# A change to a kernel

A Trainium2 kernel in raw Bass. Each change is traced through the code before it is run; then its result is given, and at the end why.

## The inputs

From the reference program:

~~~python
kernel_name = 'mk_hybrid_d2_jaxref_r8_86ac23'
~~~

The reference program's inputs, by name, type and shape:

~~~text
L0_attn_a_x: float32 [4, 512, 128]
L0_attn_a_Wq: float32 [1024, 128]
L0_attn_a_Wk: float32 [1024, 128]
L0_attn_a_Wv: float32 [1024, 128]
L0_attn_a_Wg: float32 [8, 128]
L0_attn_a_bg: float32 [8]
L0_attn_a_Wo: float32 [128, 1024]
L0_attn_a_qk_gain: float32 []
L0_attn_b_norm1_w: float32 [128]
L0_attn_b_norm2_w: float32 [128]
L0_attn_b_g_wq: float32 [128, 128]
L0_attn_b_g_kv_down: float32 [128, 32]
L0_attn_b_g_k_up: float32 [32, 32]
L0_attn_b_g_v_up: float32 [32, 32]
L0_attn_b_g_wo: float32 [128, 128]
L0_attn_b_l_wq: float32 [128, 128]
L0_attn_b_l_wk: float32 [128, 32]
L0_attn_b_l_wv: float32 [128, 32]
L0_attn_b_l_wo: float32 [128, 128]
L0_ffn_wqkv: float32 [2, 128, 1536]
L0_ffn_q_scale: float32 [2, 64]
L0_ffn_k_scale: float32 [2, 64]
L0_ffn_wo: float32 [2, 512, 128]
L0_ffn_ln_g: float32 [2, 128]
L0_ffn_ln_b: float32 [2, 128]
L0_ffn_w1: float32 [2, 128, 682]
L0_ffn_b1: float32 [2, 682]
L0_ffn_w2: float32 [2, 341, 128]
L0_ffn_b2: float32 [2, 128]
L1_attn_a_Wq: float32 [128, 128]
L1_attn_a_Wk: float32 [128, 128]
L1_attn_a_Wv: float32 [128, 128]
L1_attn_a_Wfc: float32 [128, 128]
L1_attn_b_ln_gamma: float32 [128]
L1_attn_b_ln_beta: float32 [128]
L1_attn_b_q_gamma: float32 [64]
L1_attn_b_k_gamma: float32 [64]
L1_attn_b_w_q: float32 [128, 128]
L1_attn_b_w_k: float32 [128, 128]
L1_attn_b_w_v: float32 [128, 128]
L1_attn_b_w_o: float32 [128, 128]
L1_attn_b_b_o: float32 [128]
L1_ffn_Ws: float32 [8, 128]
L1_ffn_bs: float32 [8]
L1_ffn_W1: float32 [8, 128, 128]
L1_ffn_b1: float32 [8, 128]
L1_ffn_W2: float32 [8, 128, 128]
L1_ffn_b2: float32 [8, 128]
~~~

## The kernel

This version passes the check below. Parts that the changes do not touch are left out, as marked.

~~~python
from contextlib import ExitStack
import numpy as np
import concourse.bass as bass
from concourse import mybir
STAGES = 8
ALU = mybir.AluOpType
ACT = mybir.ActivationFunctionType
F32 = mybir.dt.float32
U32 = mybir.dt.uint32
AX = mybir.AxisListType.X
P = 128
PAIR = 8
NP = 2
NB = 4
S = 512
NT = S // P
D = 128
HA, CH = 8, 64
HEADS = NB * HA
HF, DF = 8, 64
WIN = 64
TILES = 32
GROUPS = 8
# ... lines 24 to 26 left out
NG, NR, HD = 4, 4, 8
HB = NG * NR
# ... lines 29 to 33 left out
def constants():
# ... lines 35 to 49 left out
    t["rows"] = ((p[:, None] % 32) // HD == np.arange(NR)[None, :]) * 1.0
# ... lines 51 to 62 left out
    both = lambda a: np.concatenate([a, a], 1)
# ... lines 64 to 67 left out
    for name, b in (("g", 1e6), ("l", 1e4)):
        iv = (f(1) / np.power(f(b), np.arange(0, HD, 2, dtype=f) / f(HD))).astype(f)
        fq = (pos[:, None] * iv[None, :]).astype(f).astype(np.float64)
        pairs = lambda a, b: np.stack([a, b], 2).reshape(S, HD)
# ... lines 72 to 89 left out
def program(nc, x_in, w_in, c_in, r_in, out, scratch, c_at):
# ... lines 91 to 93 left out
    with ExitStack() as ctx:
        def sb(name, shape, dt=F32):
            return ctx.enter_context(nc.sbuf_tensor(name, shape, dt))
# ... lines 97 to 107 left out
        ps = ctx.enter_context(nc.psum_tensor("ps", [P, 8, 512], F32))
# ... lines 109 to 137 left out
        a_rn = carve(2 * 8).rearrange("p (z n) -> p z n", z=2)
# ... lines 139 to 165 left out
        b_qr = carve(4 * 160).rearrange("p (j h d) -> p j h d", j=NT, h=20)
        b_t = [carve(4 * 160).rearrange("p (j h d) -> p j h d", j=NT, h=20) for _ in range(2)]
        b_kr = carve(512).rearrange("p (j g r d) -> p j g r d", j=NT, g=NG, r=NR)
        b_qT = carve(2 * 512).rearrange("p (k t) -> p k t", k=2)
        b_kT = carve(2 * 2048).rearrange("p (k r t) -> p k r t", k=2, r=NR)
        b_os = carve(512).rearrange("p (j g r d) -> p j g r d", j=NT, g=NG, r=NR)
        b_oT = carve(512)
        b_oR = carve(4 * 512).rearrange("p (r t) -> p r t", r=NR)
        b_p = carve(2 * 4 * 1280).rearrange("p (z g t) -> p z g t", z=2, g=NG)
        b_vx = carve(2 * NT * P).rearrange("p (k j g d) -> p k j g d", k=2, j=NT, g=NG)
        b_ri = sb("b_ri", [P, NR, NT, NG])
# ... lines 177 to 181 left out
        c_prod = carve(2 * 2048).rearrange("p (z d n) -> p z d n", z=2, d=HD)
        c_mix = carve(2 * 2048).rearrange("p (z n) -> p z n", z=2)
        c_e = carve(2 * 256).rearrange("p (z h t) -> p z h t", z=2, h=HB)
# ... lines 185 to 187 left out
        c_sums = sb("c_sums", [P, 2, HB])
# ... lines 189 to 216 left out
        names = """lent0 lent1 lent2 lent3 ln_out pow_in pow_out dve_step act_step stage_end
            a_zero a_xT_ps a_xT a_gate_ps a_gate_in a_decay a_gsum a_spans a_gamma a_qk a_sq a_ss a_rn a_qn a_kn a_qt a_qT
            a_kt a_kT a_s a_st a_max a_exp a_raw a_sum a_p a_pt a_pT a_cross a_y a_add a_v a_vin a_wT_ps a_wT a_vo_ps a_vo
            b_zero b_xT_ps b_hT b_kvw_ps b_kvw_in b_kvq b_ss b_rn b_qn b_rt b_rope b_kr b_tps b_qT_in b_kT_in b_kT_last
# ... lines 221 to 230 left out
        batch_go = ctx.enter_context(nc.semaphore("batch_go"))
        batch_done = ctx.enter_context(nc.semaphore("batch_done"))
# ... lines 233 to 247 left out
        gs = type("GSems", (), {n: ctx.enter_context(nc.semaphore("g_" + n)) for n in g_names})
# ... lines 249 to 257 left out
        def chain(eng, sem, count):
            def after(ins):
                ins.then_inc(sem, 1)
                eng.wait_ge(sem, count.next())
            return after
        def stage_done(eng, k):
            eng.drain().then_inc(s.stage_end, 1)
# ... lines 265 to 271 left out
        def _(pe):
# ... lines 273 to 398 left out
            def prepare(k, i):
                glob, lo = k < NB, 4 if k else 0
                if i == 0:
# ... lines 402 to 406 left out
                    if k == 0:
                        pe.wait_ge(gs.rq, TILES)
                        pe.wait_ge(gs.rk, TILES)
# ... lines 410 to 412 left out
                elif i == 2:
                    pe.wait_ge(s.b_hT, k + 1)
                    pe.wait_ge(s.b_kvw_in, 1)
                    need(pe, s.b_kT_last, 2 * k)
# ... lines 417 to 423 left out
                elif i == 12:
                    pe.wait_ge(s.b_rope, k + 1)
                    pe.wait_ge(s.b_qn, k + 1)
                    transposes(lo, lambda j: b_qr[:, j, 0:HB, :].rearrange("p h d -> p (h d)"))
                    pe.wait_ge(s.b_kr, k + 1)
                    transposes(lo + 1, lambda j: b_kr[:, j].rearrange("p g r d -> p (g r d)")).then_inc(s.b_tps, 1)
            def windows(F):
                n0, m0 = TILES * F, GROUPS * F
                pe.wait_ge(gs.zero, F + 1)
# ... lines 433 to 513 left out
                def turn_y(g, t):
                    need(pe, gs.oin, n0 + tiles_by(t - 2))
                    need(pe, gs.hin, m0 + g)
                    if g < NB:
                        pe.wait_ge(gs.ln, 2 * NB * F + NB + g + 1)
# ... lines 519 to 546 left out
                for t in range(-4, TILES + 9):
# ... lines 548 to 574 left out
                    for i in {34: (0,), 35: (2,), 38: (12,)}.get(t, ()) if F == 0 else ():
                        prepare(0, i)
            def small_heads():
                unit = lambda U: (U // NR, U % NR, U < 16)
                def scores(U, j, gp):
                    k, r, glob = unit(U)
                    st = 8 * U + 2 * j + gp
                    if j == 0 and gp == 0:
                        pe.wait_ge(s.b_qT_in, k + 1)
                        pe.wait_ge(s.b_kT_in if r < 2 else s.b_kT_last, 2 * k + r % 2 + 1)
# ... lines 585 to 590 left out
                    last.then_inc(s.b_s, 1)
                def values(U, j):
                    k, r, glob = unit(U)
                    if j == 0:
                        need(pe, s.b_div, U - 1)
                        need(pe, s.b_add, k if U % 2 else 0)
                    pe.wait_ge(s.b_mask_v if j % 2 else s.b_mask_p, 2 * U + j // 2 + 1)
                    n, at = small_width(glob, j), small_at(glob, j)
                    for g in range(NG):
                        rows = slice(32 * g, 32 * g + 32)
                        last = mm(ps[rows, 6 + U % 2, j * P:j * P + n], b_vx[:, k % 2, j, g, :],
                                  b_p[:, U % 2, g, at:at + n], start=j == 0, stop=True, skip_group_check=True)
                    if j == NT - 1:
                        last.then_inc(s.b_pv, 1)
                def finish(U, j):
                    V = U - 2
                    if j == 1 and 0 <= V < 32:
                        pe.wait_ge(s.b_o_in, V + 1)
                        transposes(6 + V % 2, lambda i: b_oR[:, V % NR, i * P:(i + 1) * P]).then_inc(s.b_rT, 1)
                    k = (U - 5) // NR
                    if U % NR == 1 and 0 <= k < 2 * NB:
                        if j == 2:
                            pe.wait_ge(s.b_div, NR * k + 4)
                            transposes(7, lambda i: b_os[:, i].rearrange("p g r d -> p (g r d)"))\
                                .then_inc(s.b_oT_ps, 1)
                        elif j == 3:
                            pe.wait_ge(s.b_oT_in, k + 1)
                            for i in range(NT):
                                last = mm(ps[:, 7, i * P:(i + 1) * P], b_oT[:, i * P:(i + 1) * P],
# ... lines 620 to 625 stand in the diff
                            scores(U, j, 0)
                            scores(U, j, 1)
                        finish(U, j)
                        if U < 28:
                            prepare(U // NR + 1, NR * (U % NR) + j)
                        if 1 <= U <= 32:
                            values(U - 1, j)
            def head_attention():
                def project(u):
                    z, j = u // NT, u % NT
                    pe.wait_ge(s.c_xT, z + 1)
                    pe.wait_ge(s.c_w, 1)
                    need(pe, s.c_prod, u - 1)
                    mm(ps[:, u % 2, 0:384], c_xT[:, z % 2, j * P:(j + 1) * P], c_w, start=True, stop=True)\
                        .then_inc(s.c_qkv, 1)
                def sum_products(u):
                    pe.wait_ge(s.c_prod, u + 1)
                    need(pe, s.c_shift, u - 1)
                    for d in range(HD):
                        last = mm(ps[:, 2 + u % 2, 0:256], ident, c_prod[:, u % 2, d, :], start=d == 0, stop=d == HD - 1)
                    last.then_inc(s.c_s, 1)
                def turn_x(z):
                    pe.wait_ge(gs.ln, 4 * NB + z + 1)
                    need(pe, s.c_xT, z)
                    transposes(4, lambda j: Y[:, NT * z + j, :]).then_inc(s.c_xT_ps, 1)
                def turn_sums(z):
                    pe.wait_ge(s.c_os, NT * z + NT)
                    need(pe, s.c_oT, z)
                    transposes(5, lambda j: c_os[:, z % 2, j, :]).then_inc(s.c_oT_ps, 1)
# ... lines 655 to 812 left out
                        pe.wait_ge(s.m_exp if k else s.c_shift, TT)
                    need(pe, es.e_acc_in, (n - 1) * k + q - 1)
                    for j in range(NT):
                        last = mm(ps[:, down_banks[k][q % 2], j * P:(j + 1) * P], e_h[:, q % 2, j * P:(j + 1) * P],
                                  W("e_w2", 128 * e, 128 * e + 128), start=True, stop=True)
                    last.then_inc(es.e_down, 1)
                for q in range(n + 1):
                    if q < n:
                        up(q)
                    if q:
                        down(q - 1)
                    if k == 0 and q == 6:
                        turn_sums(NB - 1)
                    if k == 0 and q == 7:
                        rows_out(NB - 1)
                    for c in range(1, NB):
                        if q == turned_at[c]:
                            turn_routed_x(k, c)
                        elif q == turned_at[c] + 1:
                            logits(k, c)
                        elif q == turned_at[c] + 5:
                            turn_scaled_x(k, c)
                        elif q == turned_at[c] + 6:
                            ranks(k, c)
            pe.wait_ge(s_loaded, 32)
            linear_attention()
            pe.drain().then_inc(batch_done, 1)
            if STAGES >= 2:
                pe.wait_ge(s_rest, 16)
# ... lines 842 to 850 stand in the diff
            if STAGES >= 4:
                pe.wait_ge(batch_go, 4)
                pe.sem_inc(batch_seen, 1)
                windows(1)
                pe.drain().then_inc(batch_done, 1)
            if STAGES >= 5:
                pe.wait_ge(batch_go, 5)
                pe.sem_inc(batch_seen, 1)
                head_attention()
            if STAGES >= 7:
                pe.wait_ge(batch_go, 6)
                pe.sem_inc(batch_seen, 1)
                full_attention()
        @block.scalar
        def _(act):
            steps_done = Count()
            after = chain(act, s.act_step, steps_done)
            copy = lambda o, i: act.activation(o, i, ACT.Copy)
            def linear_attention():
                def keep_x(z):
                    act.wait_ge(s.a_xT_ps, z + 1)
                    copy(a_xT[:, z, :], ps[:, 7 - z % 2, :]).then_inc(s.a_xT, 1)
                def log_gates():
                    act.wait_ge(s.a_gate_in, 1)
                    after(act.activation(a_gate, a_gate, ACT.Exp, scale=-1.0))
                    act.activation(a_gate, a_gate, ACT.Ln, bias=1.0).then_inc(s.a_decay, 1)
                def decays():
                    act.wait_ge(s.a_spans, 1)
                    for k, n in ((0, 3), (2, 2), (4, 1)):
# ... lines 880 to 950 left out
            def prepare(k, i):
# ... lines 952 to 966 left out
                elif i == 14:
                    act.wait_ge(s.b_kT_in, 2 * k + 2)
                    for r in range(2, NR):
                        act.activation(b_kT[:, k % 2, r, :], ps[:, lo + 1, :], ACT.Copy, scale=C("rows", r, r + 1))\
                            .then_inc(s.b_kT_last, 1)
            def windows(F):
                n0, m0 = TILES * F, GROUPS * F
# ... lines 974 to 1038 left out
                for t in range(-4, TILES + 9):
# ... lines 1040 to 1063 left out
                    for i in {34: (1,), 36: (6,), 39: (13, 14)}.get(t, ()) if F == 0 else ():
                        prepare(0, i)
            def small_heads():
                def finish(U, j):
                    k = (U - 5) // NR
                    if U % NR == 1 and 0 <= k < 2 * NB and j == 2:
# ... lines 1070 to 1072 left out
                for U in range(34):
                    k, glob = U // NR, U < 16
                    for j in range(NT):
                        if U < 32:
                            for gp in range(2):
# ... lines 1078 to 1082 left out
                                act.activation(b_p[:, U % 2, 2 * gp:2 * gp + 2, at:at + n], ps[:, b:b + 2, 0:n],
                                               ACT.Exp, scale=float(HD) ** -0.5).then_inc(s.b_exp, 1)
                        finish(U, j)
                        if U < 28:
                            prepare(k + 1, NR * (U % NR) + j)
            def head_attention():
# ... lines 1089 to 1098 left out
                def exps(u):
                    act.wait_ge(s.c_shift, u + 1)
                    act.activation(c_e[:, u % 2], c_e[:, u % 2], ACT.Exp, scale=float(HD) ** -0.5).then_inc(s.c_exp, 1)
                copy(c_w[:, 0:256].rearrange("p (b d h) -> p b d h", b=2, h=HB),
                     W("c_qkv", 0, 256).rearrange("p (b h d) -> p b d h", b=2, h=HB))
# ... lines 1104 to 1208 left out
            def keep_scaled_x(k, c):
                act.wait_ge(es.e_xsT_ps, NB * k + c + 1)
                copy(e_xs[:, c, :], ps[:, front_bank[k], :]).then_inc(es.e_xsT_in, 1)
            def experts(k, keep_sums=None):
                n = E * NB
                for q in range(n):
                    act.wait_ge(es.e_up, n * k + q + 1)
                    need(act, es.e_down, n * k + q - 1)
                    act.activation(e_h[:, q % 2, :], ps[:, up_banks[k][q % 2], :], ACT.Relu,
                                   bias=W("e_b1", q % E, q % E + 1)).then_inc(es.e_relu, 1)
                    if k == 0 and q == 4:
                        norm_routed(0, 2)
                    if k == 0 and q == 6:
                        keep_sums(NB - 1)
                    if q == (11 if k == 0 else 4):
                        norm_routed(k, 3)
                    for c in range(1, NB):
                        if q == turned_at[c]:
                            keep_routed_x(k, c)
                        elif q == turned_at[c] + 2:
                            exps_routed(k, c)
                        elif q == turned_at[c] + 5:
                            keep_scaled_x(k, c)
            linear_attention()
            act.drain().then_inc(batch_done, 1)
            if STAGES >= 2:
                act.wait_ge(s_rest, 16)
                act.wait_ge(batch_go, 2)
# ... lines 1237 to 1245 stand in the diff
            if STAGES >= 4:
                act.wait_ge(batch_go, 4)
                act.sem_inc(batch_seen, 1)
                windows(1)
                act.drain().then_inc(batch_done, 1)
            if STAGES >= 5:
                act.wait_ge(batch_go, 5)
                act.sem_inc(batch_seen, 1)
                steps_done.n = 0
                head_attention()
            if STAGES >= 7:
                act.wait_ge(batch_go, 6)
                act.sem_inc(batch_seen, 1)
                steps_done.n = 0
                full_attention()
        @block.vector
        def _(dve):
            steps_done, asked, stepped, rooted = Count(), Count(), Count(), Count()
            def after(ins, windowed=False):
                ins.then_inc(gs.dve_step if windowed else s.dve_step, 1)
                count = stepped if windowed else steps_done
                dve.wait_ge(gs.dve_step if windowed else s.dve_step, count.next())
            tt, ts, stt = dve.tensor_tensor, dve.tensor_scalar, dve.scalar_tensor_tensor
            def root(n, ins):
                ins.then_inc(s.pow_in, 1)
                asked.next()
            def rooted_in():
                dve.wait_ge(s.pow_out, asked.n)
# ... lines 1274 to 1285 left out
            def wide(ap, shape, axis):
                return ap.unsqueeze(axis).broadcast_to(shape)
# ... lines 1288 to 1309 left out
            def linear_attention():
# ... lines 1311 to 1340 left out
                def maxima(n):
# ... lines 1342 to 1344 left out
                    for j in range(NT):
                        ins = dve.tensor_tensor_reduce(a_sc[:, j, :], ps[:, 3, j * P:(j + 1) * P], C("mask_a"),
                                                       -float(P) ** -0.5, 3e38, ALU.add, ALU.min,
                                                       nma[:, c + j:c + j + 1])
                    ins.then_inc(s.a_max, 1)
# ... lines 1350 to 1358 left out
                def cross(n):
# ... lines 1360 to 1363 left out
                    for i in range(NT - 1):
                        k = 2 * (NT - 1 - i)
                        ins = tt(a_mt[:, n % 2, i, P:P + CH * k].rearrange("p (k t) -> p k t", t=CH),
                                 cross_ps(i).rearrange("p (k t) -> p k t", t=CH),
                                 wide(a_dec[:, 0:k, i, z, h], [P, k, CH], 2), ALU.mult)
                    ins.then_inc(s.a_cross, 1)
# ... lines 1370 to 1394 left out
                for t in range(-2, HEADS + 2):
# ... lines 1396 to 1409 left out
                    if 8 <= t < 16:
                        ins = rotary(t // 4 - 2, t % 4)
                        if t == 15:
                            ins.then_inc(s_tabs, 1)
# ... lines 1414 to 1422 left out
            def prepare(k, i):
# ... lines 1424 to 1436 left out
                    after(ts(b_ms[:, :], b_rs[:, 80:84], EPS6, None, ALU.mult))
                elif i == 3:
                    dve.wait_ge(s.b_kvq, k + 1)
                    if k == 0:
                        dve.wait_ge(gs.pv, TILES)
                    dve.tensor_copy(b_qk[:, :, 0:HB, :], q.rearrange("p j (h d) -> p j h d", h=HB))
                    after(dve.tensor_copy(b_qk[:, :, HB:20, :], kv[:, :, 0:32].rearrange("p j (h d) -> p j h d", h=NG)))
                    after(tt(b_sq[:, :, :], b_qk.rearrange("p j h d -> p j (h d)"),
                             b_qk.rearrange("p j h d -> p j (h d)"), ALU.mult))
                elif i == 4:
                    ss = b_rs[:, 0:80]
                    after(dve.tensor_reduce(ss, b_sq.rearrange("p j (h d) -> p (j h) d", d=HD), AX, ALU.add))
                    ss = ss.rearrange("p (j h) -> p j h", j=NT)
                    stt(ss, ss, 1.0 / HD, wide(b_ms[:, :], [P, NT, 20], 2), ALU.mult, ALU.add).then_inc(s.b_ss, 1)
                elif i == 7:
                    dve.wait_ge(s.b_rn, k + 1)
                    if k >= 2:
                        dve.wait_ge(s.b_pv, 4 * k - 4)
                    need(dve, s.b_rope, k)
                    after(tt(flat(b_qk), flat(b_qk), wide(b_rs[:, 0:80], [P, 80, HD], 2), ALU.mult))
                    tt(b_vx[:, k % 2, :, :, 0:HD], kv[:, :, 32:64].rearrange("p j (h d) -> p j h d", h=NG),
                       b_rs[:, 80:84].unsqueeze(2).unsqueeze(3).broadcast_to([P, NT, NG, HD]), ALU.mult)\
                        .then_inc(s.b_qn, 1)
                elif i == 8:
                    nm = "g" if glob else "l"
                    cos = wide(C("cos_" + nm).rearrange("p (j d) -> p j d", j=NT), [P, NT, 20, HD], 2)
                    sin = wide(C("sin_" + nm).rearrange("p (j d) -> p j d", j=NT), [P, NT, 20, HD], 2)
                    tt(b_t[0], b_qk, cos, ALU.mult)
                    tt(b_t[1], b_qk, sin, ALU.mult).then_inc(s.b_rt, 1)
# ... lines 1466 to 1474 stand in the diff
                        ts(b_kT[:, k % 2, r, :], ps[:, lo + 1, :], C("rows", r, r + 1), None, ALU.mult)\
                            .then_inc(s.b_kT_in, 1)
            def windows(F):
                n0, m0 = TILES * F, GROUPS * F
                heads = lambda t: t.rearrange("p (h d) -> p h d", h=HF)
                halves = lambda t: t.rearrange("p (i f) -> p f i", f=2)
                def reciprocals(n, hf):
                    N = n0 + n
                    ri, rs = halves(g_ri)[:, hf, :], halves(g_rs[:, n % 2, :])[:, hf, :]
                    dve.wait_ge(gs.exp, 2 * N + hf + 1)
                    if hf:
                        need(dve, gs.odd, N)
                        dve.reciprocal(ri, rs).then_inc(gs.odd_ri, 1)
                    else:
                        need(dve, gs.even, N)
                        after(dve.reciprocal(ri, rs), True)
                def scale_even(n):
                    probs = g_p[:, n % 2, 0:4, :]
                    tt(probs, probs, wide(halves(g_ri)[:, 0, :], [P, 4, P], 2), ALU.mult).then_inc(gs.even, 1)
                def minima(n, hf):
                    N = n0 + n
                    dve.wait_ge(gs.s, N + 1)
                    dve.wait_ge(gs.root, N + 1)
                    need(dve, gs.exp, 2 * N - 1 + hf)
                    for i in range(4):
                        h = 2 * i + hf
                        last = dve.tensor_tensor_reduce(g_sc[:, 4 * hf + i, :], ps[:, 4 + hf, i * P:(i + 1) * P],
                                                        C("mask_f" if n % NT else "mask_f0"), g_ss[:, n % 2, h:h + 1],
# ... lines 1503 to 1539 left out
                dve.wait_ge(gs.zero, F + 1)
                for t in range(-4, TILES + 9):
# ... lines 1542 to 1552 left out
                    if live(t):
                        minima(t, 1)
                    if at_step(t, 6):
                        dve.wait_ge(gs.sh, 176 * (m0 + group + 1))
                        norm_stats(1, g_h)
                        norm_var(1)
                    if live(t + 2):
                        rope_k(t + 2)
                    if live(t - 2):
                        add_out(t - 2)
                    if fresh:
                        norm_apply(0, y, x, gs.ln)
                    if live(t + 2):
                        rope_q(t + 2)
                    for lag, half, c in FFN_STEPS:
                        if half == 1 and at_step(t, lag):
                            mid((t - lag) // 4, c)
                    if at_step(t, 7):
                        need(dve, gs.hnt, m0 + group)
                        norm_apply(1, g_hn, g_h, gs.h2)
                    if live(t + 2):
                        sums(t + 2)
                    if live(t):
                        reciprocals(t, 0)
                        scale_even(t)
                    if at_step(t, 12):
                        add_down((t - 12) // 4)
                    if F == 0 and t == TILES + 1:
                        dve.wait_ge(gs.y, NB + 1)
# ... lines 1582 to 1588 stand in the diff
                def mask(U, j):
                    glob = U < 16
                    dve.wait_ge(s.b_exp, 8 * U + 2 * j + 2)
                    n, at = small_masked(glob, j), small_at(glob, j)
                    v = b_p[:, U % 2, :, at:at + n]
                    m = C("causal" if glob else "local", 0, n)
                    tt(v, v, m.unsqueeze(1).broadcast_to([P, NG, n]), ALU.mult).then_inc(s.b_mask_v, 1)
                def finish(U, j):
                    V = U - 2
                    if j == 0 and 0 <= V < 32:
                        dve.wait_ge(s.b_pv, V + 1)
                        need(dve, s.b_rT, V - 3)
                        dve.tensor_copy(b_oR[:, V % NR, :], ps[:, 6 + V % 2, :]).then_inc(s.b_o_in, 1)
                    if j == 1 and 0 <= V < 32:
                        r = V % NR
                        dve.wait_ge(s.b_rT, V + 1)
                        if r == 0:
                            need(dve, s.b_oT_ps, V // NR)
                        o = ps[:, 6 + V % 2, :].rearrange("p (j g n) -> p j g n", j=NT, g=NG)
                        need(dve, s.b_div, V - 3)
                        after(dve.reciprocal(b_ri[:, r], o[:, :, :, HD]))
                        tt(b_os[:, :, :, r, :], o[:, :, :, 0:HD], wide(b_ri[:, r], [P, NT, NG, HD], 3), ALU.mult)\
                            .then_inc(s.b_div, 1)
                    k = (U - 5) // NR
                    if U % NR == 1 and 0 <= k < 2 * NB and j == 3:
                        dve.wait_ge(s.b_out, k + 1)
                        to = stream(k) if k < NB else X[:, NT * (k - NB):NT * (k - NB) + NT, :]
                        if k >= NB:
                            dve.wait_ge(s.b_xy, k - NB + 1)
                        tt(to, to, ps[:, 7, :].rearrange("p (j d) -> p j d", j=NT), ALU.add).then_inc(s.b_add, 1)
                for U in range(34):
                    for j in range(NT):
# ... lines 1621 to 1623 left out
                        if U < 28:
                            prepare(U // NR + 1, NR * (U % NR) + j)
# ... lines 1626 to 1628 left out
            def head_attention():
                heads = lambda ap: ap.rearrange("p (d h) -> p d h", h=HB)
                full = [P, HD, HB, HB]
                def products(u):
                    dve.wait_ge(s.c_kv, u + 1)
                    need(dve, s.c_s, u - 1)
                    tt(c_prod[:, u % 2].rearrange("p d (h t) -> p d h t", h=HB),
                       heads(ps[:, u % 2, 0:128]).unsqueeze(3).broadcast_to(full),
                       heads(c_kv[:, u % 4, 0:128]).unsqueeze(2).broadcast_to(full), ALU.mult).then_inc(s.c_prod, 1)
                def shift(u):
# ... lines 1639 to 1642 left out
                    sc = ps[:, 2 + u % 2, 0:256].rearrange("p (h t) -> p h t", h=HB)
                    after(dve.tensor_reduce(mxa[:, :], sc, AX, ALU.max))
                    tt(c_e[:, u % 2], sc, wide(mxa[:, :], [P, HB, HB], 2), ALU.subtract).then_inc(s.c_shift, 1)
# ... lines 1646 to 1651 left out
                def values(u):
# ... lines 1653 to 1658 left out
                    after(dve.tensor_reduce(red, c_mix[:, u % 2].rearrange("p (n t) -> p n t", t=HB), AX, ALU.add))
                    tt(c_os[:, z % 2, j, :].rearrange("p (h d) -> p h d", h=HB), red.rearrange("p (h d) -> p h d", h=HB),
                       wide(c_sums[:, u % 2, :], [P, HB, HD], 2), ALU.mult).then_inc(s.c_os, 1)
# ... lines 1662 to 1700 left out
            def full_attention():
# ... lines 1702 to 1708 left out
                def normalise(z):
                    need(dve, s.m_tk, z)
                    for c, dst in enumerate((m_qn, m_kn)):
                        dve.wait_ge(s.m_rn, 2 * z + c + 1)
                        src = ps[:, 5 + c, :].rearrange("p (n d) -> p n d", d=DF)
                        ins = tt(dst.rearrange("p j (h d) -> p (j h) d", d=DF), src,
                                 wide(m_rn[:, 8 * c:8 * c + 8], [P, 8, DF], 2), ALU.mult)
                    ins.then_inc(s.m_norm, 1)
# ... lines 1717 to 1778 left out
            def by_expert(ap):
                return ap.unsqueeze(2).broadcast_to([P, NT, E])
# ... lines 1781 to 1800 left out
            def route(k, c):
# ... lines 1802 to 1813 left out
                tt(e_xl[:, at, :], e_xl[:, at, :], e_m[:, 3, at].unsqueeze(2).broadcast_to([P, NT, D]), ALU.mult)\
# ... lines 1815 to 1833 left out
            def experts(k, values=None, add_rows=None):
                n = E * NB
                def unit(q):
# ... lines 1837 to 1842 left out
                    for j in range(NT):
                        i = NT * c + j
                        if q == 0:
                            ins = ts(e_acc[:, i, :], ps[:, down_banks[k][0], j * P:(j + 1) * P], e_oh[:, i, 0:1], None,
                                     ALU.mult)
                            continue
                        ins = stt(e_acc[:, i, :], ps[:, down_banks[k][q % 2], j * P:(j + 1) * P], e_oh[:, i, e:e + 1],
                                  e_acc[:, i, :], ALU.mult, ALU.add)
                        if q == n - 1:
                            ins.then_inc(es.e_tile, 1)
                    if q < n - 1:
                        ins.then_inc(es.e_acc_in, 1)
                for q in range(n):
                    unit(q)
                    if k == 0 and q == 3:
                        values(TT - 1)
                        centre(0, 2)
                    if k == 0 and q == 7:
                        add_rows(NB - 1)
                        variance(0, 3)
                    if q == (9 if k == 0 else 1):
                        centre(k, 3)
                    for c in range(1, NB):
                        if q == turned_at[c]:
                            shift_routed(k, c)
                        elif q == turned_at[c] + 1:
                            route(k, c)
                        elif q == turned_at[c] + 5:
                            prefix(k, c)
                    if q == turned_at[3] + 5:
                        places_of_all(k)
                dve.wait_ge(es.e_tile, NT * (k + 1))
            dve.wait_ge(s_x, 16)
            linear_attention()
            dve.drain().then_inc(batch_done, 1)
            if STAGES >= 2:
                dve.wait_ge(s_rest, 16)
                dve.wait_ge(batch_go, 2)
# ... lines 1881 to 1889 stand in the diff
            if STAGES >= 4:
                dve.wait_ge(batch_go, 4)
                dve.sem_inc(batch_seen, 1)
                windows(1)
                dve.drain().then_inc(batch_done, 1)
            if STAGES >= 5:
                dve.wait_ge(batch_go, 5)
                dve.sem_inc(batch_seen, 1)
                steps_done.n = 0
                head_attention()
                dve.drain().then_inc(batch_done, 1)
            if STAGES >= 7:
                dve.wait_ge(batch_go, 6)
                dve.sem_inc(batch_seen, 1)
                steps_done.n = 0
                full_attention()
            dve.drain().then_inc(s_tabs, 1)
        @block.gpsimd
        def _(pool):
            asked, stepped, rooted = Count(), Count(), Count()
            def root(n, at=0):
                pool.wait_ge(s.pow_in, asked.next())
                pool.tensor_tensor(rstd[:, at:at + n], rstd[:, at:at + n], C("neghalf", 0, n), ALU.pow)\
                    .then_inc(s.pow_out, 1)
            def stepped_after(ins):
                ins.then_inc(gs.pool_step, 1)
                pool.wait_ge(gs.pool_step, stepped.next())
            def linear_attention():
                def root(z):
# ... lines 1919 to 1921 left out
                def divide(n):
# ... lines 1923 to 1925 left out
                    for rows in (slice(0, CH), slice(CH, P)):
                        to = a_p[rows, :, rows]
                        ins = pool.tensor_tensor(to, a_e[rows, :, rows],
                                                 ria[rows, c:c + 4].unsqueeze(2).broadcast_to([CH, NT, CH]), ALU.mult)
                        if rows.start == 0:
                            stepped_after(ins)
                    ins.then_inc(s.a_p, 1)
# ... lines 1933 to 1949 left out
            def small_heads():
# ... lines 1951 to 1954 left out
                for U in range(34):
                    glob = U < 16
                    for j in range(NT):
                        if U < 32 and j % 2 == 0:
# ... lines 1959 to 1962 left out
                            pool.tensor_tensor(v, v, m.unsqueeze(1).broadcast_to([P, NG, n]), ALU.mult)\
                                .then_inc(s.b_mask_p, 1)
                        if U < 32:
                            prepare(U // NR + 1, NR * (U % NR) + j)
                        if j == 2 and U in (2, 6):
                            root4()
            def zero_values():
                zeroed = b_vx.rearrange("p k j g d -> p (k j g) d")
                pool.memset(zeroed, 0.0)
                pool.drain()
                pool.memset(zeroed[:, :, HD:HD + 1], 1.0).then_inc(s.b_zero, 1)
            def prepare(k, i):
                if i == 9 and k < 2 * NB:
# ... lines 1976 to 1978 left out
                    pool.tensor_tensor(pairs(b_qr), pairs(b_t[0]), pairs(b_t[1])[:, :, ::-1], ALU.add)\
# ... lines 1980 to 1985 left out
            def windows(F):
                n0, m0 = TILES * F, GROUPS * F
# ... lines 1988 to 2002 left out
                def roots_k(n):
# ... lines 2004 to 2007 left out
                    pool.tensor_tensor(heads(g_kr), heads(g_kr),
                                       ss[:, 8:16].unsqueeze(2).broadcast_to([P, HF, DF]), ALU.mult).then_inc(gs.ka, 1)
# ... lines 2010 to 2012 left out
                def add_bias(g):
# ... lines 2014 to 2021 left out
                    pool.tensor_tensor(to, to, R("b2", D * l, D * l + D).unsqueeze(1).broadcast_to([P, NT, D]), ALU.add)\
                        .then_inc(gs.b2, 1)
                def scale_odd(n):
                    probs = g_p[:, n % 2, 4:8, :]
                    ri = g_ri.rearrange("p (i f) -> p f i", f=2)[:, 1, :]
                    pool.wait_ge(gs.odd_ri, n0 + n + 1)
                    pool.tensor_tensor(probs, probs, ri.unsqueeze(2).broadcast_to([P, 4, P]), ALU.mult)\
                        .then_inc(gs.odd, 1)
                stepped_after(pool.memset(g_vx[0:64, 0, :], 0.0))
                stepped_after(pool.memset(g_kT[:, :, 0:WIN], 0.0))
                stepped_after(pool.memset(g_hT[64:128, :, 0:1], 0.0))
                stepped_after(pool.memset(g_h[0:1, 0, 64:128], 0.0))
                pool.sem_inc(gs.zero, 1)
                for t in range(-4, TILES + 9):
                    if at_step(t, -4) and t < 12:
                        root4(0)
                    if F == 0 and t == TILES + 1:
                        zero_values()
                        root4(0)
                    if at_step(t, 6):
                        root4(1)
                    if live(t + 2):
                        turn_pairs(t + 2)
                        roots_k(t + 2)
                    if live(t):
                        scale_odd(t)
                    if live(t + 2):
                        roots_q(t + 2)
                    if at_step(t, 8):
# ... lines 2051 to 2057 stand in the diff
                    pool.wait_ge(s.c_exp, u + 1)
                    need(pool, s.c_os, u - 1)
                    full = [P, HB, HD, HB]
                    vals = c_kv[:, u % 4, 128:256].rearrange("p (t d) -> p d t", t=HB)
                    pool.tensor_tensor(c_mix[:, u % 2].rearrange("p (h d t) -> p h d t", h=HB, t=HB),
                                       c_e[:, u % 2].unsqueeze(2).broadcast_to(full),
                                       vals.unsqueeze(1).broadcast_to(full), ALU.mult).then_inc(s.c_mix, 1)
                for t in range(-6, TT + 1):
                    z, r = (t + 6) // NT, (t + 6) % NT
                    if 0 <= t - 1 < TT:
                        mix(t - 1)
                    if z < NB and r == 0:
                        pool.wait_ge(gs.var, rooted.next())
                        pool.tensor_tensor(g_rstd[:, 0, :], g_rstd[:, 0, :], C("neghalf", 0, NT), ALU.pow)\
                            .then_inc(gs.root4, 1)
                    if t in (8, 12):
                        root_routed(0, t // NT - 2)
                root_routed(0, 2)
                experts(0)
            def full_attention():
                for t in range(-9, TT):
                    if before_batch(t, 9):
                        pool.wait_ge(gs.var, rooted.next())
                        pool.tensor_tensor(g_rstd[:, 0, :], g_rstd[:, 0, :], C("neghalf", 0, NT), ALU.pow)\
                            .then_inc(gs.root4, 1)
                    if before_batch(t, 7):
                        z = (t + 7) // NT
                        x = X[:, NT * z:NT * z + NT, :]
                        pool.wait_ge(gs.ln, 5 * NB + z + 1)
                        pool.tensor_tensor(x, x, R("bo").unsqueeze(1).broadcast_to([P, NT, D]), ALU.add)\
# ... lines 2088 to 2106 left out
                        i = NT * c + j
                        pool.indirect_dma_start(e_acc[:, i, :] if c else e_bias[:, j, :], None, b2_rows[:, :],
                                                bass.IndirectOffsetOnAxis(ap=e_rt[:, i:i + 1], axis=0))\
                            .then_inc(b2_sem[c], 16)
                def send(i):
                    pool.indirect_dma_start(rows[:, :], bass.IndirectOffsetOnAxis(ap=e_idx[:, i:i + 1], axis=0),
                                            e_acc[:, i, :], None, compute_op=ALU.add).then_inc(es.e_sent, 16)
                pool.wait_ge(es.e_b2_rows, 16)
                fetch_biases(0)
                fetch_biases(1)
                if k == 0:
                    root_routed(0, 3)
                fetch_biases(2)
                pool.wait_ge(b2_sem[0], 16 * NT * (k + 1))
                pool.wait_ge(es.e_acc_in, (E * NB - 1) * k + E)
                pool.tensor_tensor(e_acc[:, 0:NT, :], e_acc[:, 0:NT, :], e_bias, ALU.add).then_inc(es.e_bias_in, 1)
                fetch_biases(3)
                pool.wait_ge(es.e_idx_in, k + 1)
                pool.wait_ge(es.e_kept, 16 * (k + 1))
                pool.wait_ge(es.e_bias_in, k + 1)
                for i in range(TT):
                    if i % NT == 0 and 0 < i < TT - NT:
                        pool.wait_ge(es.e_acc_in, (E * NB - 1) * k + E * (i // NT + 1))
                    if i >= TT - NT:
                        pool.wait_ge(es.e_tile, NT * k + i - (TT - NT) + 1)
                    send(i)
            linear_attention()
            pool.drain().then_inc(batch_done, 1)
            if STAGES >= 2:
# ... lines 2136 to 2144 stand in the diff
            if STAGES >= 4:
                pool.wait_ge(batch_go, 4)
                pool.sem_inc(batch_seen, 1)
                windows(1)
                pool.drain().then_inc(batch_done, 1)
            if STAGES >= 5:
                pool.wait_ge(batch_go, 5)
                pool.sem_inc(batch_seen, 1)
                head_attention()
            if STAGES >= 7:
                pool.wait_ge(batch_go, 6)
                pool.sem_inc(batch_seen, 1)
                full_attention()
        @block.sync
        def _(sp):
            sp.dma_start(X[:, :, :], x_in.rearrange("b (t p) d -> p (b t) d", p=P)).then_inc(s_x, 16)
            sp.dma_start(Ct[:, :], c_in).then_inc(s_loaded, 16)
            sp.dma_start(Rt[:, :], r_in.broadcast_to([P, r_cols])).then_inc(s_loaded, 16)
            first_cols = w_at["f_wqkv"][0]
            sp.dma_start(Wt[:, 0:first_cols], w_in[:, 0:first_cols]).then_inc(s_first, 16)
            sp.dma_start(Wt[:, first_cols:], w_in[:, first_cols:]).then_inc(s_rest, 16)
            at, _ = w_at["e_b2"]
            sp.dma_start(b2_rows, w_in[0:E, at:at + D]).then_inc(es.e_b2_rows, 16)
            def clear():
                sp.sem_clear(range(first, first + len(own)))
                sp.sem_clear(batch_done)
                sp.sem_inc(batch_go, 1)
            def keep(to):
                sp.dma_start(to, X[:, :, :]).then_inc(es.e_kept, 16)
            def back():
                sp.wait_ge(es.e_sent, 16 * TT)
                rows = scratch.rearrange("(i p) d -> p i d", p=P)
                for z in range(NB):
                    at = slice(NT * z, NT * z + NT)
                    sp.dma_start(X[:, at, :], rows[:, at, :]).then_inc(back_sem[z], 16)
            def windows(F):
                n0, m0 = TILES * F, GROUPS * F
                def lookback(n):
                    N, j = n0 + n, n % NT
                    sp.wait_ge(gs.vin, N + 1)
                    need(sp, gs.pv, N - 3)
                    sp.dma_start(g_vx[64:128, j, :], g_v[0:64, j, :]).then_inc(vx_sem[j], 16)
                    if j:
                        sp.dma_start(g_vx[0:64, j, :], g_v[64:128, j - 1, :]).then_inc(vx_sem[j], 16)
                def shift(n):
                    N, i, j = n0 + n, n % TT, n % NT
                    sp.wait_ge(gs.add, N + 1)
                    need(sp, gs.h2, m0 + n // NT)
                    sp.dma_start(g_h[1:P, j, 64:128], Y[0:P - 1, i, 64:128]).then_inc(gs.sh, 16)
                    sp.dma_start(g_h[:, j, 0:64], Y[:, i, 0:64]).then_inc(gs.sh, 16)
                    if j < NT - 1:
                        sp.dma_start(g_h[0:1, j + 1, 64:128], Y[P - 1:P, i, 64:128]).then_inc(gs.sh, 16)
                sp.wait_ge(gs.zero, F + 1)
                for t in range(-4, TILES + 9):
                    if live(t - 2):
                        shift(t - 2)
                    if live(t + 2):
                        lookback(t + 2)
            numbers = sorted(sem_number(sems[n]) for n in own)
            first = numbers[0]
            assert numbers == list(range(first, first + len(own)))
            sp.sem_inc(batch_go, 1)
            sp.wait_ge(batch_done, 4)
# ... lines 2208 to 2215 stand in the diff
                clear()
            if STAGES >= 4:
                windows(1)
                sp.wait_ge(batch_done, 4)
                clear()
            if STAGES >= 5:
                sp.wait_ge(s.c_add, NB)
                keep(scratch.rearrange("(i p) d -> p i d", p=P))
                back()
                sp.wait_ge(batch_done, 1)
                clear()
            if STAGES >= 7:
                sp.wait_ge(s.m_out, TT)
                keep(out.rearrange("b (t p) d -> p (b t) d", p=P))
            sp.wait_ge(s_tabs, 2)
            sp.wait_ge(es.e_kept, 32)
            sp.wait_ge(es.e_sent, 32 * TT)
def head(n):
    return 0 <= n < HEADS
def live(n):
    return 0 <= n < TILES
def tiles_by(n):
    return min(max(n + 1, 0), TILES)
def at_step(t, lag):
    return (t - lag) % 4 == 0 and 0 <= (t - lag) // 4 < GROUPS
def groups_by(t, lag):
    return min(max((t - lag) // 4 + 1, 0), GROUPS)
def gates_by(t):
    return sum(groups_by(t, lag) for lag, half, _ in FFN_STEPS if not half)
# ... lines 2245 to 2319 left out
~~~

## The check

Each version is built for the chip and then run in the instruction-level simulator with its race detector on. The run must end, and the outputs must be finite and agree with the reference within bounds. A version can fail by a data race, a semaphore race, a deadlock, NaN or inf, wrong values, a read of memory that it has not written, or a refusal by the build. The simulator fills memory that was never written with NaN and refuses most reads of bytes that still belong to an earlier tile.

## Change 1, to the kernel above

~~~diff
--- before.py
+++ after.py
@@ -620,6 +620,7 @@
                                           W("b_gwo" if k < NB else "b_lwo"), start=True, stop=True)
                             last.then_inc(s.b_out, 1)
                 pe.wait_ge(s.b_zero, 1)
+                pe.wait_ge(s.b_kT_last, 2)
                 for U in range(34):
                     for j in range(NT):
                         if U < 32:
@@ -842,9 +843,8 @@
                 pe.wait_ge(batch_go, 2)
                 pe.sem_inc(batch_seen, 1)
                 windows(0)
-                pe.drain().then_inc(batch_done, 1)
             if STAGES >= 3:
-                pe.wait_ge(batch_go, 3)
+                pe.wait_ge(gs.y, GROUPS)
                 pe.sem_inc(batch_seen, 1)
                 small_heads()
                 pe.drain().then_inc(batch_done, 1)
@@ -1237,9 +1237,8 @@
                 act.sem_inc(batch_seen, 1)
                 steps_done.n = 0
                 windows(0)
-                act.drain().then_inc(batch_done, 1)
             if STAGES >= 3:
-                act.wait_ge(batch_go, 3)
+                act.wait_ge(gs.y, GROUPS)
                 act.sem_inc(batch_seen, 1)
                 small_heads()
                 act.drain().then_inc(batch_done, 1)
@@ -1466,9 +1465,8 @@
                 elif i == 11:
                     dve.wait_ge(s.b_rope, k + 1)
                     need(dve, s.b_tps, k)
-                    for r in range(NR):
-                        ins = dve.tensor_copy(b_kr[:, :, :, r, :], b_qr[:, :, HB:20, :])
-                    ins.then_inc(s.b_kr, 1)
+                    dve.tensor_copy(b_kr, b_qr[:, :, HB:20, :].unsqueeze(3).broadcast_to([P, NT, NG, NR, HD]))\
+                        .then_inc(s.b_kr, 1)
                 elif i == 13:
                     dve.wait_ge(s.b_tps, k + 1)
                     for r in range(2):
@@ -1582,7 +1580,8 @@
                         fresh_rows(0)
                     for i in {33: (0,), 35: (3, 4), 37: (7, 8), 38: (11,), 39: (13,)}.get(t, ()) if F == 0 else ():
                         prepare(0, i)
-                    if F == 0 and t == TILES + 8:
+                    if F == 0 and t == TILES + 4:
+                        dve.wait_ge(gs.y, NB + 2)
                         fresh_rows(1)
                 dve.wait_ge(gs.y, m0 + GROUPS)
             def small_heads():
@@ -1881,9 +1880,8 @@
                 dve.sem_inc(batch_seen, 1)
                 steps_done.n = 0
                 windows(0)
-                dve.drain().then_inc(batch_done, 1)
             if STAGES >= 3:
-                dve.wait_ge(batch_go, 3)
+                dve.wait_ge(gs.y, GROUPS)
                 dve.sem_inc(batch_seen, 1)
                 small_heads()
                 dve.drain().then_inc(batch_done, 1)
@@ -2051,7 +2049,7 @@
                         add_bias((t - 8) // 4)
                     if F == 0 and t == TILES + 5:
                         prepare(0, 9)
-                    if F == 0 and t == TILES + 8:
+                    if F == 0 and t == TILES + 4:
                         root4(0)
             def head_attention():
                 def mix(u):
@@ -2136,9 +2134,8 @@
                 pool.wait_ge(batch_go, 2)
                 pool.sem_inc(batch_seen, 1)
                 windows(0)
-                pool.drain().then_inc(batch_done, 1)
             if STAGES >= 3:
-                pool.wait_ge(batch_go, 3)
+                pool.wait_ge(gs.y, GROUPS)
                 pool.sem_inc(batch_seen, 1)
                 small_heads()
                 pool.drain().then_inc(batch_done, 1)
@@ -2208,8 +2205,6 @@
             clear()
             if STAGES >= 2:
                 windows(0)
-                sp.wait_ge(batch_done, 4)
-                sp.sem_clear(batch_done)
                 sp.sem_inc(batch_go, 1)
             if STAGES >= 3:
                 sp.wait_ge(batch_done, 4)
~~~

### Trace

1. The hunks in order.
 - PE `small_heads`: adds `pe.wait_ge(s.b_kT_last, 2)` before the U loop.
 - PE, ACT, DVE and Pool stage 2: each loses `drain().then_inc(batch_done, 1)`, and its wait `batch_go >= 3` becomes `gs.y >= GROUPS` (8).
 - DVE `prepare` i == 11: four copies into `b_kr` become one copy from a broadcast of `b_qr[:, :, HB:20, :]`, still one increment of `s.b_kr`.
 - DVE `windows`: `fresh_rows(1)` moves from t = 40 to t = 36, behind a new `gs.y >= NB + 2`.
 - Pool `windows`: the matching `root4(0)` moves from t = 40 to t = 36.
 - SP stage 2: loses `wait_ge(batch_done, 4)` and `sem_clear(batch_done)`, and keeps `sem_inc(batch_go, 1)`.

2. Counting `batch_go` and `batch_done`. SP raises `batch_go` to 1 at its start. After the first `wait_ge(batch_done, 4)`, `clear()` clears `batch_done` and raises `batch_go` to 2. After SP's `windows(0)` it becomes 3, with no engine waiting for that value. SP then waits for `batch_done` 4. The only increments left to meet that wait are the four drains after `small_heads()`, since the window drains are gone. The earlier four were cleared before `batch_go` 2, on which every engine waits before `windows(0)`. Then `clear()` makes `batch_go` 4, as the stage 4 engines expect. Every increment of `batch_go` is SP's, so no wait is met by a different source. The counts close.

3. Could the range clear of `own` hit a live wait? It comes after all four engines have drained `small_heads`. The windows clear was of `batch_done` only, so no step count was reset between windows(0) and small_heads before either, and `steps_done.n = 0` is not needed at stage 3. The `gs` counts run on across F (`2 * NB * F`, `m0`, `4 * NB + z + 1`), so they are not among the cleared ones, and `gs.y >= 8` means the end of F = 0.

4. What does `gs.y >= 8` prove? DVE runs `add_down((t - 12) // 4)` at t = 12, 16, ..., 40, that is groups 0 to 7. `dve.wait_ge(gs.y, m0 + GROUPS)` shows that eight increments are the full count. The body of `add_down` is left out. Group 7's add consumes the last down product, hence the last FFN half, the last `h2`, the last `gs.sh` at 176 per group, and the last window outputs. On DVE itself everything before t = 40 is earlier in a strict FIFO queue: `prepare(0, 13)` at 39, `prepare(0, 11)` at 38, `fresh_rows(1)` at 36. The work not covered is the tail of other engines' `prepare(0, i)`, chiefly ACT's (13, 14) at t = 39.

5. Follow that tail into PSUM. For k = 0, `lo` is 0, so PE's i == 12 transposes fill banks 0 and 1. DVE reads `ps[:, lo + 1, :]` for r = 0, 1 (b_kT_in 1, 2), and ACT then waits `b_kT_in >= 2` and reads bank 1 for r = 2, 3 (b_kT_last 1, 2). Scores at U = 0 write `ps[:, b:b + 2]` pairs; the choice of `b` is left out, so banks 0 and 1 must be assumed among them. Without the barrier, `scores(0, 0, 0)` waits only for `b_qT_in >= 1` and `b_kT_in >= 1`, and PE could write bank 1 under ACT's read. The Trainium skill's PSUM page says that such a pair on one bank × quadrant is an unarbitrated collision. The new `pe.wait_ge(s.b_kT_last, 2)` stands before the loop: value 2 comes from ACT's r = 3 read, later in ACT's FIFO than its r = 2 read and its i == 13 read of bank 0. DVE's reads precede it through `b_kT_in >= 2`. Both increments of that semaphore are ACT's. The hole is covered for all of U = 0.

6. Can this new wait hang? ACT's i == 14 runs in ACT's own `windows(0)` and needs PE's i == 12 (t = 38, before `small_heads`) and DVE's i == 13. None of them depends on PE's `small_heads`. No cycle.

7. Next the first trips of `prepare(1, i)`, formerly behind a barrier.
 - Banks from `lo = 4`: windows scores at `ps[:, 4 + hf, ...]` were last read by `minima(31)`, long before `gs.y` 8; the FFN up products, in these banks too, are last read by `mid`, also before `gs.y` 8.
 - `b_qk`: DVE wrote and read it itself; i == 3 of k = 1 comes after DVE's own wait for `gs.y` 8, whose last increment is on a DVE instruction later than those reads.
 - `b_t`: read by Pool's `prepare(0, 9)` and rewritten by DVE in i == 8 of k = 1; i == 7 has `need(dve, s.b_rope, k)`, needing 1. DVE also met `b_rope >= 1` at t = 38.
 - `b_kr`: `need(dve, s.b_tps, k)` needs 1 for k = 1, and DVE met `b_tps >= 1` at t = 39.
 - `b_qr`: rewritten by Pool's `prepare(1, 9)` at U = 2. Its guard is left out, but Pool's `gs.y >= 8` wait comes after DVE's `b_tps >= 1` at t = 39, so PE's reads are finished.
 - `b_kT[:, 1]` is another slot.

8. Carved memory shared with windows buffers: `b_p` is first written by ACT's `b_exp` activation, and ACT has itself waited for `gs.y >= 8`. `b_vx` was zeroed by Pool at t = 33; `pe.wait_ge(s.b_zero, 1)` remains, and values read slot 0 after `prepare(0, 7)` on DVE at t = 37, which precedes `gs.y` 8. SP's window DMAs carry `gs.sh` and `vx_sem` to consumers of the windows. No unordered pair is printed here.

9. `fresh_rows(1)` at t = 36: are its rows complete? `add_down(5)` ran at t = 32, giving six increments; `NB + 2` = 6, so the self-wait is already met, with group 5 (batch 1 of the second layer) finished. The helper's body is left out. The order of DVE requests is `fresh_rows(0)` at 33, `norm_var(1)` at 34, `fresh_rows(1)` at 36; Pool answers `root4(0)` at 33, `root4(1)` at 34, `root4(0)` at 36. The two sequences match.

10. Does the pair hang at t = 36? Pool reaches its `root4(0)` after `add_bias(7)`, lag 8. The wait of `add_bias` is left out; DVE's earlier work at t = 35 (`norm_apply(1)`, lag 7) is already issued before `fresh_rows(1)`. DVE's `add_down(6)` at t = 36 needs the bias of group 6, added at Pool's t = 32. Pool's `prepare(0, 9)` at 37 needs DVE's i == 8 at 37, after both. No backward edge appears. If the normalised output shares a buffer with batch 0's, DVE has met `b_kvq >= 1` in i == 3 at t = 35, which follows PE's transposes of batch 0.

11. The single `b_kr` copy. The source slice is [128, 4, 4, 8]; `unsqueeze(3)` and the broadcast give [128, 4, 4, 4, 8], with free steps 160, 8, 0, 1. The destination `p j g r d` is the same shape and contiguous, 512 elements. That is four free dims on the source. The Trainium skill's SBUF page describes an operand as a 4-D tensor layout with the partition count held separately, so four pairs fit; the three-pattern layout of tensor_tensor does not concern a copy. The values equal the four copies: r is a repeat. The inc fires once per k as before, so `b_kr >= k + 1` holds.

12. Weighing. No certain fault is found. The riskiest new access is PE's first score matmul into banks that `prepare(0, 13..14)` still drains, closed by `pe.wait_ge(s.b_kT_last, 2)`. What remains uncertain is a window access hidden in omitted lines that `gs.y` 8 does not order, which would show as a data race, and whether four free dims are accepted. The forecast is a pass.

Verdict before the run: it passes the check (chance of passing: 80 in 100).

### Result

The version passed the check.

## Why change 1 passed

A near version failed with a data race:

~~~text
PsumBankConflict: PSUM bank conflict (core 0): PE WRITE(ps) and the earlier Activation READ(ps) both use PSUM bank 1, partitions 0-31, and nothing orders them: the earlier instruction is Activation instruction #916 and engine PE is only synchronized with Activation instructions through #914.
Prior Instruction I-13885 : ACT Activation out=[dt.float32@arena_set+6272:[[24576, 128], [1, 512]]] in=[dt.float32@ps_set+512:[[4096, 128], [1, 512]], 0, dt.float32@consts_set+1059:[[2556, 128], [1, 1]], 0] func=ActivationFunctionType.Copy  update:S[a_ss]++1
[cut]
~~~

From that version to this one:

~~~diff
--- before.py
+++ after.py
@@ -621,4 +621,5 @@
                             last.then_inc(s.b_out, 1)
                 pe.wait_ge(s.b_zero, 1)
+                pe.wait_ge(s.b_kT_last, 2)
                 for U in range(34):
                     for j in range(NT):
@@ -1465,7 +1466,6 @@
                     dve.wait_ge(s.b_rope, k + 1)
                     need(dve, s.b_tps, k)
-                    for r in range(NR):
-                        ins = dve.tensor_copy(b_kr[:, :, :, r, :], b_qr[:, :, HB:20, :])
-                    ins.then_inc(s.b_kr, 1)
+                    dve.tensor_copy(b_kr, b_qr[:, :, HB:20, :].unsqueeze(3).broadcast_to([P, NT, NG, NR, HD]))\
+                        .then_inc(s.b_kr, 1)
                 elif i == 13:
                     dve.wait_ge(s.b_tps, k + 1)
~~~

PE writes score banks with no batch barrier in between: each compute engine now passes from `windows(0)` to `small_heads()` on `gs.y >= 8`. That count closes the printed FFN work, but not ACT's `prepare(0, 14)` at t = 39, whose two copies read `ps[:, lo + 1, :]`, bank 1 at `lo = 0`. For U = 0, `scores(0, 0, 0)` prints waits only for `b_qT_in >= 1` and `b_kT_in >= 1`; neither covers those copies.

The line that keeps it right is `pe.wait_ge(s.b_kT_last, 2)`. ACT alone increments that semaphore, once for r = 2 and once for r = 3, so 2 means both reads of bank 1 are complete.

The near version lacks the line. Its message names a PE write and ACT instruction #916 reading bank 1 with func Copy and a constants-column scale, while PE is synchronised with ACT only through #914. That fits the copies of i == 14, likely r = 3. The PE instruction is cut off; it is likely a first score matmul. The printed update name `a_ss` is that of the semaphore which `b_kT_last` names here, so the match rests on the update as well as on bank, function and scale. The other differing part, the `b_kr` copy, touches no PSUM.

The deciding rule is the message's: the bank's two accesses need an order. The Trainium skill's PSUM page likewise calls for semaphores by bank × quadrant.

The trace in hindsight. Step 5 decided it: it named ACT's late reads of bank 1 and closed them with the count of 2, the very pair type the near run reports. Step 5 took the score bank `b` and ACT's "i == 13 read of bank 0" from left-out lines; the near run confirms that PE writes bank 1 with an ACT read of bank 1 unordered, but says nothing of bank 0. Steps 9 and 10 rested on the left-out bodies of `fresh_rows`, `add_down` and `add_bias`, and step 8 on the left-out arena layout. The pass settles, for the build and simulator, the doubts of step 12: no flagged window access escapes `gs.y` 8, and the four-free-dim `b_kr` copy is accepted. On a chip: not run.

To carry over. When a drain barrier between two phases gives way to one progress count, list the last PSUM reads on every engine that the count does not cover, and check that the next phase's first PE write to each such bank waits for the last of those reads.
